# A change to a kernel

A Trainium2 kernel in raw Bass. Each change is traced through the code before it is run; then its result is given, and at the end why.

## The inputs

From the reference program:

~~~python
kernel_name = 'mk_conv_preact_d2_conv_nchw512_r4_75d9f8'
~~~

The reference program's inputs, by name, type and shape:

~~~text
x: float32 [32, 128, 28, 28]
L0_conv_weight: float32 [128, 128, 3, 3]
L0_conv_bias: float32 [128]
L0_conv_mask_weight: float32 [128]
L0_conv_filter: float32 [128, 1]
L1_conv_ln_w: float32 [128]
L1_conv_ln_b: float32 [128]
L1_conv_q_w: float32 [128, 128]
L1_conv_k_w: float32 [128, 128]
L1_conv_v_w: float32 [128, 128]
L1_conv_o_w: float32 [128, 128]
L1_conv_W1: float32 [8, 16, 16]
L1_conv_b1: float32 [8, 1, 16]
L1_conv_ttt_ln_w: float32 [8, 16]
L1_conv_ttt_ln_b: float32 [8, 16]
L1_conv_lr_w: float32 [8, 1, 128]
L1_conv_lr_b: float32 [8, 1, 1]
L1_conv_tok_idx_delta: float32 [16]
L1_conv_post_w: float32 [128]
L1_conv_post_b: float32 [128]
~~~

## The kernel

This version passes the check below. Parts that the changes do not touch are left out, as marked.

~~~python
from contextlib import ExitStack
import numpy as np
import concourse.bass as bass
from concourse import mybir
ALU = mybir.AluOpType
ACT = mybir.ActivationFunctionType
AX = mybir.AxisListType
F32 = mybir.dt.float32
F16 = mybir.dt.float16
B, C, H, W = 32, 128, 28, 28
HW = H * W
PH, PW = H + 2, W + 2
GN_CH = 4
NH, HD, CS = 8, 16, 16
GB = 8
NG = B // GB
# ... lines 17 to 21 left out
HALF = ROWS * W
RING = 24
FRONT = B - GB
CONV_SCALE = 256.0
W_SCALE = 256.0
STATE_SCALE = 16.0
ROUND = 12582912.0
PROJ = 3 * C + NH
# ... lines 30 to 37 left out
        self.sem, self.names = sem, names.split()
    def count(self, name, turn):
        return turn * len(self.names) + self.names.index(name) + 1
class Step:
    def __init__(self, sem):
        self.sem = sem
    def count(self, turn):
        return turn + 1
# ... lines 46 to 50 left out
    def count(self, turn):
        return (turn // len(self.sems) + 1) * self.each
# ... lines 53 to 55 left out
    def cut(self, shape, dt=F32):
        n = 1
        for d in shape:
            n *= d
        words = n if dt == F32 else n // 2
        piece = self.raw[:, self.at:self.at + words]
        self.at += words
        if dt != F32:
            piece = piece.bitcast(dt)
        if len(shape) == 1:
            return piece
        letters = "abcdefg"[:len(shape)]
        sizes = {k: d for k, d in zip(letters[1:], shape[1:])}
        return piece.rearrange(f"p ({' '.join(letters)}) -> p {' '.join(letters)}", **sizes)
def program(nc, x, convw, vecs, wqkvl, wo, rows, w1b1, gmat, ramp, ident, causal, blk, invtok, rope, out):
    ctx = ExitStack()
    with ctx:
        def sb(name, shape, dt=F32):
            return ctx.enter_context(nc.sbuf_tensor(name, shape, dt))
        def sem(name):
            return ctx.enter_context(nc.semaphore(name))
        def steps(name, names):
            return Steps(sem(name), names)
# ... lines 79 to 86 left out
        vec = sb("vec", [C, NVEC])
        row = sb("row", [128, NROW])
        rope_s = sb("rope_s", [128, 2, NCH, HD])
        ident_s = sb("ident_s", [128, 128])
        wo_s = sb("wo_s", [C, C])
        wo_p = sb("wo_p", [C, C])
        out_bias = sb("out_bias", [C, 1])
        bias = sb("bias", [128, PROJ])
        g2 = sb("g2", [128, C])
        blk16 = sb("blk16", [128, 128], F16)
        fold16 = sb("fold16", [128, CS], F16)
        tok = sb("tok", [128, CS])
        cmask = sb("cmask", [128, CS])
# ... lines 100 to 106 stand in the diff
        b16 = sb("b16", [128, GP, 2, 2, SC], F16)
        lssq = sb("lssq", [128, 2, GP])
        lstd = sb("lstd", [128, 2, GP])
        lrstd = sb("lrstd", [128, 2, GP])
        lgt = sb("lgt", [128, 3, 2, GP, NH])
        gate = sb("gate", [128, 3, 2, GP, NH])
        zs = sb("zs", [128, 4, GP * NH])
        m12 = sb("m12", [128, 2, GP * NH])
        osm = sb("osm", [128, 3, GP * NH])
        ost = sb("ost", [128, GP, 6])
        omv = sb("omv", [128, GP, 2])
        ostd = sb("ostd", [128, 2, GP])
        late = sb("late", [128, 20480])
        kqk = sb("kqk", [128, 3 * 4 * NH * GB * 2 * HD], F16)
        work = sb("work", [128, 13312])
        xres = late[:, 0:RING * HW].rearrange("c (b n) -> c b n", n=HW)
        second = Carver(late)
        mbd = second.cut([NG, NH, GB, CS, 2], F16)
        ktqt1 = second.cut([2, NG, NH, GB, CS, 2], F16)
        ktqt0 = second.cut([2, NG, NH, GB, CS, 2], F16)
# ... lines 127 to 130 left out
        blocks = kqk[:, :].rearrange("p (o g h b d a) -> p o g h b d a", o=3, g=NG, h=NH, b=GB, a=2)
# ... lines 132 to 145 left out
        conv = Carver(work)
        convw_s = late[:, RING * HW:RING * HW + 9 * C].rearrange("c (t o) -> c t o", o=C)
        convw16 = conv.cut([2, 9, C], F16)
        gx = conv.cut([4, HW])
        mk = conv.cut([HW])
        pad = conv.cut([2, 2, PH, PW], F16)
        xm = conv.cut([2, HW])
        xs32 = conv.cut([2, HW])
        xs16 = conv.cut([2, HW, 2], F16)
        gmat_s = conv.cut([C])
        ramp_s = conv.cut([2, H])
        bn = conv.cut([2, 2, 6])
        mv = conv.cut([B, 2])
        mv1 = conv.cut([2, 2])
        mean_off = conv.cut([B])
        cmb = conv.cut([B])
        gstd = conv.cut([B])
# ... lines 163 to 171 stand in the diff
        hl16 = scan.cut([2, 2, NG, C, 2], F16)
        nrm = scan.cut([3, SC])
        ra = scan.cut([2, SC])
        rb = scan.cut([2, SC])
        qk = scan.cut([2, SC])
        qo = scan.cut([6, SC])
        u = scan.cut([4, SC])
        kqt16 = scan.cut([2, NG, NH, CS, 2], F16)
        mc16 = scan.cut([NG * C, 2], F16)
# ... lines 181 to 190 left out
        assert conv.at <= 13312 and scan.at <= 13312
# ... lines 192 to 199 left out
        s_group = [sem(f"x_group_{q}_loaded") for q in range(NG)]
# ... lines 201 to 203 left out
        s_convw = sem("conv_weights_loaded")
        s_const = sem("constants_set")
        s_mwn = sem("mask_weight_prepared")
# ... lines 207 to 212 left out
        s_x2 = [sem(f"x2_group_{q}_stored") for q in range(NG)]
        s_xs = [sem(f"xs_buffer_{k}_stored") for k in range(2)]
        s_xs_early = sem("xs_first_half_landed")
        bn1 = steps("image_stats", "half0 half1 image aggr")
        gn_v = steps("group_norm_vector", "off sq var scale shift")
        gn_p = steps("group_norm_means", "mean var")
# ... lines 219 to 225 stand in the diff
        ev_v = steps("conv_added", "half0 half1 bn0 bn1 image aggr")
        xs_a = steps("image_scaled", "whole high")
        xs_p = step("image_low")
        xs_landed = landed("xs", 2, 2)
        xr_landed = landed("xr", 2, 2)
        y_stored = landed("y", 2)
# ... lines 232 to 292 left out
        post_root_done = step("post_root")
        post_inverse_done = step("post_inverse")
        post_norm_done = step("post_norm")
        post_turn_done = step("post_turn")
        post_copy_done = step("post_copy")
# ... lines 298 to 304 stand in the diff
            return xres[:, b % RING, :]
        def heads(ap):
            return ap.rearrange("p (h d) -> p h d", d=HD)
        def over_dims(ap):
            n = ap.shape[1]
            return ap.rearrange("p (h o) -> p h o", o=1).to_broadcast([128, n, HD])
        def over_pair(ap):
            return ap.rearrange("p (o c) -> p o c", o=1).to_broadcast([128, GP, C])
# ... lines 313 to 318 left out
        def scaled_at(b):
            q, i = (b - 2) // GB - 1, (b - 2) % GB
            if q < 0 or i > 5:
                return []
            return [GB * q + k for k in ([i] if i < 4 else [4 + 2 * (i - 4), 5 + 2 * (i - 4)])]
        @block.sync
        def _(sp):
            for dst, src in ((vec[:, :], vecs), (gmat_s, gmat), (ramp_s.rearrange("c a i -> c (a i)"), ramp)):
# ... lines 327 to 329 left out
            sp.dma_start(convw_s.rearrange("c t o -> c (t o)"), convw).then_inc(s_convw, 16)
            sp.wait_ge(s_first, 48)
            for dst, src in ((row[:, :], rows), (wo_s[:, :], wo), (wqkvl_s, wqkvl), (ident_s[:, :], ident),
# ... lines 333 to 338 left out
            def x2_store(q):
                sp.wait_ge(ev_v.sem, ev_v.count("half1", GB * q + GB - 1))
                at = (GB * q) % RING
                if q == NG - 1:
# ... lines 343 to 355 left out
            for b in range(B):
                if b % GB == 0 and b > 0:
                    x2_store(b // GB - 1)
                for i in scaled_at(b):
# ... lines 360 to 376 left out
            x2_store(NG - 1)
# ... lines 378 to 443 left out
                sp.wait_ge(y_stored.sem(NCH - 1 - k), y_stored.count(NCH - 1 - k))
        @block.gpsimd
        def _(pool):
            pool.memset(pad[:, :, :, :, :], 0.0).then_inc(s_const, 1)
            pool.memset(eps_s[:, 0:1], 1e-5).then_inc(s_const, 1)
# ... lines 449 to 456 stand in the diff
            def relu_low(b):
                pool.wait_ge(cv_s.sem, cv_s.count("high", b))
                pool.tensor_tensor(pad[:, b % 2, 1, 1:H + 1, 1:W + 1], xm[:, b % 2, :].rearrange("p (i j) -> p i j", j=W),
                                   pad[:, b % 2, 0, 1:H + 1, 1:W + 1], ALU.subtract).then_inc(cv_p.sem, 1)
            def scaled_low(b):
                pool.wait_ge(xs_a.sem, xs_a.count("high", b))
                pool.tensor_tensor(xs16[:, b % 2, :, 1], xs32[:, b % 2, :], xs16[:, b % 2, :, 0], ALU.subtract).then_inc(xs_p.sem, 1)
# ... lines 464 to 466 left out
            for b in range(B):
# ... lines 468 to 473 left out
                for i in scaled_at(b):
# ... lines 475 to 485 left out
            def o_sum_q(s):
                pool.wait_ge(o_scaled_done.sem, o_scaled_done.count(s))
                pool.wait_ge(q_out_done.sem, q_out_done.count(s))
                pool.tensor_tensor(oo, oo, qo[:, s % 6, :], ALU.add).then_inc(o_sum_q_done.sem, 1)
            @guard
            def w_low(s):
                c, p = s // 2, s % 2
                pool.wait_ge(w_high_done.sem, w_high_done.count(s))
                pool.tensor_tensor(w16[:, p, (c + 1) % 2, 1, :], wst[:, p, :], w16[:, p, (c + 1) % 2, 0, :],
                                   ALU.subtract).then_inc(w_low_done.sem, 1)
            @guard
            def b_low(s):
                c, p = s // 2, s % 2
                pool.wait_ge(b_high_done.sem, b_high_done.count(s))
                pool.tensor_tensor(b16[:, p, (c + 1) % 2, 1, :], bst[:, p, :], b16[:, p, (c + 1) % 2, 0, :],
                                   ALU.subtract).then_inc(b_low_done.sem, 1)
# ... lines 502 to 508 left out
            def g_hat(s):
                pool.wait_ge(g_scaled_done.sem, g_scaled_done.count(s))
                pool.wait_ge(target_done.sem, target_done.count(s))
                pool.tensor_tensor(gp[:, 0, :], gp[:, 0, :], u[:, s % 4, :], ALU.add).then_inc(g_hat_done.sem, 1)
# ... lines 513 to 517 left out
            def g_both(s):
                pool.wait_ge(g_centre_done.sem, g_centre_done.count(s))
                pool.wait_ge(g_along_done.sem, g_along_done.count(s))
                pool.tensor_tensor(gp[:, 0, :], gp[:, 0, :], gp[:, 1, :], ALU.subtract).then_inc(g_both_done.sem, 1)
            @guard
            def rope_sin(s):
# ... lines 524 to 529 left out
                for lo, other in ((0, 8), (8, 0)):
                    table = rope_s[:, 1, n, lo:lo + 8].rearrange("p (o d) -> p o d", o=1).to_broadcast([128, 2 * GP * NH, 8])
# ... lines 532 to 534 left out
            def rope_sum(s):
# ... lines 536 to 541 left out
                pool.tensor_tensor(qk.rearrange("p o c -> p (o c)"), ra.rearrange("p o c -> p (o c)"),
                                   rb.rearrange("p o c -> p (o c)"), ALU.add).then_inc(rope_sum_done.sem, 1)
            @guard
            def q_out(s):
# ... lines 546 to 548 left out
                pool.tensor_tensor(pair(qo[:, s % 6, :]), pair(qk[:, 0, :]), over_pair(row[:, R_B:R_B + C]), ALU.add).then_inc(q_out_done.sem, 1)
# ... lines 550 to 556 left out
            def target(s):
                pool.wait_ge(k_scaled_done.sem, k_scaled_done.count(s))
                pool.wait_ge(norm_done.sem, norm_done.count(s))
                pool.tensor_tensor(u[:, s % 4, :], u[:, s % 4, :], nrm[:, 2, :], ALU.subtract).then_inc(target_done.sem, 1)
# ... lines 561 to 590 left out
        def _(act):
            act.wait_ge(s_const, N_CONST)
            def gn_root(i, first, n):
                act.wait_ge(gn_p.sem, gn_p.count("var", i))
                act.activation(gstd[:, first:first + n], p_gn[:, B:B + n], ACT.Sqrt, bias=eps_s[:, 0:1]).then_inc(gn_s.sem, 1)
            def normalise(b):
# ... lines 597 to 606 stand in the diff
                act.wait_ge(cv_s.sem, cv_s.count("relu", b))
                if b >= 2:
                    act.wait_ge(cv_t.sem, cv_t.count("half1", b - 2))
# ... lines 610 to 616 stand in the diff
                               scale=gscale[:, b:b + 1]).then_inc(xs_a.sem, 1)
                act.wait_ge(xs_a.sem, xs_a.count("whole", b))
# ... lines 619 to 652 stand in the diff
            @guard
            def x_square(s):
                act.wait_ge(project_done.sem, project_done.count(s))
                if s >= 2:
                    act.wait_ge(ln_root_done.sem, ln_root_done.count(s - 2))
                for k in range(GP):
                    last = act.activation(p_j[k][:, 3 * C:4 * C], p_j[k][:, 3 * C:4 * C], ACT.Square, accum_out=lssq[:, s % 2, k:k + 1])
                last.then_inc(x_square_done.sem, 1)
            @guard
            def ln_root(s):
# ... lines 663 to 665 left out
                act.activation(lstd[:, s % 2, :], lssq[:, s % 2, :], ACT.Sqrt, bias=eps_s[:, 3:4],
                               scale=W_SCALE * W_SCALE / C).then_inc(ln_root_done.sem, 1)
            @guard
            def qk_high(s):
# ... lines 670 to 673 left out
                for o in range(2):
                    at = o if c % 2 == 1 else 1 - o
                    last = act.activation(hl16[:, c % 2, at, g:g + GP, :, 0], pair(qk[:, o, :]), ACT.Copy)
# ... lines 677 to 684 left out
            def turned_copy(s, o):
                g = GP * (s % 2)
                return act.activation(kqt16[:, o, g:g + GP, :, :, :].rearrange("p g h t a -> p g a (h t)"),
                                      p_kt[:, :].rearrange("p (g a n) -> p g a n", g=GP, a=2), ACT.Copy)
# ... lines 689 to 704 left out
            def m_high(c):
# ... lines 706 to 708 left out
                act.activation(mc16[:, :, 0], p_m[:, :], ACT.Copy).then_inc(m_high_done.sem, 1)
# ... lines 710 to 716 left out
            def z_root(s):
# ... lines 718 to 720 left out
                act.activation(zs[:, 1, :], zs[:, 0, :], ACT.Sqrt, bias=eps_s[:, 2:3], scale=1.0 / HD).then_inc(z_root_done.sem, 1)
            @guard
            def w_high(s):
# ... lines 724 to 727 left out
                act.activation(w16[:, p, (c + 1) % 2, 0, :], wst[:, p, :], ACT.Copy).then_inc(w_high_done.sem, 1)
            @guard
            def b_high(s):
# ... lines 731 to 734 left out
                act.activation(b16[:, p, (c + 1) % 2, 0, :], bst[:, p, :], ACT.Copy).then_inc(b_high_done.sem, 1)
            @guard
            def g_high(s):
# ... lines 738 to 741 left out
                act.activation(g16[:, s % 2, 0, :], gr, ACT.Copy).then_inc(g_high_done.sem, 1)
# ... lines 743 to 749 left out
            def o_root(s):
# ... lines 751 to 753 left out
                act.activation(osm[:, 1, :], osm[:, 0, :], ACT.Sqrt, bias=eps_s[:, 2:3], scale=1.0 / HD).then_inc(o_root_done.sem, 1)
            @guard
            def post_root(s):
# ... lines 757 to 759 left out
                act.activation(ostd[:, 0, :], omv[:, :, 1], ACT.Sqrt, bias=eps_s[:, 1:2]).then_inc(post_root_done.sem, 1)
            @guard
            def post_norm(s):
# ... lines 763 to 765 left out
                for k in range(GP):
                    last = act.activation(on[:, k * C:(k + 1) * C], oo[:, k * C:(k + 1) * C], ACT.Copy, scale=ostd[:, 1, k:k + 1])
                last.then_inc(post_norm_done.sem, 1)
            @guard
            def post_copy(s):
# ... lines 771 to 773 left out
                act.activation(ont, p_out[:, 0:SC], ACT.Copy).then_inc(post_copy_done.sem, 1)
# ... lines 775 to 779 left out
            def xr_load(c):
                if c == 0:
                    for q in range(NG):
                        act.wait_ge(s_x2[q], 16 if q == NG - 1 else 16 * GB)
# ... lines 784 to 826 left out
        def _(dve):
            def stats_half(b, h):
                dve.bn_stats(bn[:, 0, h, :], image_of(b)[:, h * HALF:(h + 1) * HALF]).then_inc(bn1.sem, 1)
            def stats_image(b):
                dve.wait_ge(bn1.sem, bn1.count("half1", b))
                dve.bn_aggr(mv1[:, 0, :], bn[:, 0, :, :].rearrange("c h k -> c (h k)")).then_inc(bn1.sem, 1)
            def stats_kept(b):
                dve.wait_ge(bn1.sem, bn1.count("image", b))
                dve.tensor_copy(mv[:, b, :], mv1[:, 0, :]).then_inc(bn1.sem, 1)
            def gn_centre(i, first, n):
                cols = slice(first, first + n)
                dve.wait_ge(gn_p.sem, gn_p.count("mean", i))
                dve.tensor_tensor(mean_off[:, cols], mv[:, cols, 0], p_gn[:, 0:n], ALU.subtract).then_inc(gn_v.sem, 1)
                dve.wait_ge(gn_v.sem, gn_v.count("off", i))
                dve.tensor_tensor(cmb[:, cols], mean_off[:, cols], mean_off[:, cols], ALU.mult).then_inc(gn_v.sem, 1)
                dve.wait_ge(gn_v.sem, gn_v.count("sq", i))
                dve.tensor_tensor(cmb[:, cols], cmb[:, cols], mv[:, cols, 1], ALU.add).then_inc(gn_v.sem, 1)
            def gn_scale(i, first, n):
                cols = slice(first, first + n)
                dve.wait_ge(gn_s.sem, gn_s.count(i))
                dve.reciprocal(gscale[:, cols], gstd[:, cols]).then_inc(gn_v.sem, 1)
                dve.wait_ge(gn_v.sem, gn_v.count("scale", i))
                dve.scalar_tensor_tensor(out=gshift[:, cols], in0=p_gn[:, 0:n], scalar=-1.0, in1=gscale[:, cols],
                                         op0=ALU.mult, op1=ALU.mult).then_inc(gn_v.sem, 1)
# ... lines 851 to 876 stand in the diff
                dve.reciprocal(cen[:, 4:5], cen[:, 3:4]).then_inc(cv_v.sem, 1)
            @when_image
            def mask_ratio(b):
                dve.wait_ge(cv_v.sem, cv_v.count("inv", b))
                dve.tensor_scalar(cen[:, 5:7], cen[:, 0:2], cen[:, 4:5], 1.0, ALU.mult, ALU.max).then_inc(cv_v.sem, 1)
# ... lines 882 to 912 stand in the diff
                dve.wait_ge(cv_p.sem, cv_p.count("mask", b))
                if b >= 2:
                    dve.wait_ge(cv_p.sem, cv_p.count("lo", b - 2))
                dve.scalar_tensor_tensor(out=xm[:, p, :], in0=mk, scalar=-1.0, in1=gx[:, b % 4, :],
                                         op0=ALU.max, op1=ALU.mult).then_inc(cv_v.sem, 1)
            def add_conv(b, h):
                dve.wait_ge(cv_t.sem, cv_t.count(f"half{h}", b))
                dve.wait_ge(cv_g.sem, cv_g.count("bias", b))
                part = image_of(b)[:, h * HALF:(h + 1) * HALF]
                dve.scalar_tensor_tensor(out=part, in0=p_conv[b % 2][h][:, 0:HALF], scalar=1.0 / CONV_SCALE, in1=part,
                                         op0=ALU.mult, op1=ALU.add).then_inc(ev_v.sem, 1)
            @when_image
# ... lines 925 to 927 left out
            @when_image
            def sum_image(b):
                dve.wait_ge(ev_v.sem, ev_v.count("bn1", b))
                dve.bn_aggr(mv1[:, 1, :], bn[:, 1, :, :].rearrange("c h k -> c (h k)")).then_inc(ev_v.sem, 1)
            @when_image
            def sum_kept(b):
                dve.wait_ge(ev_v.sem, ev_v.count("image", b))
                dve.tensor_copy(mv[:, b, :], mv1[:, 1, :]).then_inc(ev_v.sem, 1)
            dve.wait_ge(s_const, N_CONST)
            dve.wait_ge(s_first, 48)
# ... lines 938 to 945 stand in the diff
                    dve.wait_ge(bn1.sem, bn1.count("aggr", b - 1))
                stats_half(b, 0)
# ... lines 948 to 971 stand in the diff
                ins.then_inc(s_prep, 1)
                dve.wait_ge(s_prep, done[0])
            dve.wait_ge(s_tables, 16 * 9)
            prepared(dve.tensor_copy(blk16[:, :], blk_s))
            prepared(dve.tensor_tensor(tok[:, :], invtok_s, row[:, R_DELTA:R_DELTA + CS], ALU.add))
            prepared(dve.tensor_scalar(tok[:, :], tok[:, :], 0.0, None, ALU.max))
            prepared(dve.tensor_tensor(cmask[:, :], causal_s, tok[:, :], ALU.mult))
            prepared(dve.tensor_reduce(fold, ident_s[:, :].rearrange("p (b t) -> p t b", t=CS), AX.X, ALU.add))
# ... lines 980 to 982 left out
            prepared(dve.tensor_reduce(wmean, heads(w1f), AX.X, ALU.add))
            prepared(dve.tensor_scalar(wmean, wmean, 1.0 / HD, None, ALU.mult))
            prepared(dve.tensor_tensor(heads(w1f), heads(w1f), over_dims(wmean), ALU.subtract))
            for k, (state, scale) in enumerate(((wst, STATE_SCALE), (bst, STATE_SCALE / CS))):
                start = w1b1_s[:, k, :].rearrange("p (o c) -> p o c", o=1).to_broadcast([128, NG, C])
                prepared(dve.tensor_scalar(state[:, :, :].rearrange("p k (g c) -> p (k g) c", c=C), start, scale, None, ALU.mult))
            for state, halves in ((wst, w16), (bst, b16)):
                prepared(dve.tensor_copy(halves[:, :, 0, 0, :], state[:, :, :]))
                prepared(dve.tensor_tensor(halves[:, :, 0, 1, :], state[:, :, :], halves[:, :, 0, 0, :], ALU.subtract))
# ... lines 992 to 994 left out
            prepared(dve.tensor_scalar(ln_rep, ident_s[:, :], 0.0, vec[:, V_LNB:V_LNB + 1], ALU.mult, ALU.add))
            prepared(dve.tensor_scalar(mean_m, ident_s[:, :], 0.0, 1.0 / C, ALU.mult, ALU.add))
            prepared(dve.tensor_scalar(wa16[:, 3 * C:4 * C], ident_s[:, :], -1.0 / C, None, ALU.add))
            prepared(dve.tensor_scalar(wo_p[:, :], wo_s[:, :], vec[:, V_PW:V_PW + 1], None, ALU.mult))
            assert done[0] == N_PREP, done[0]
            def fold_weights():
# ... lines 1001 to 1007 left out
                folded(dve.tensor_copy(bias[:, 0:2 * C], p_y[:, 0:2 * C]))
                folded(dve.tensor_tensor(bias[:, 2 * C:3 * C], p_y[:, 2 * C:3 * C], ln_rep, ALU.subtract))
                folded(dve.tensor_tensor(bias[:, 3 * C:PROJ], p_y[:, 3 * C:PROJ], row[:, R_LRB:R_LRB + NH], ALU.add))
                folded(dve.tensor_tensor(whi, wc, p_x[0][:, 0:PROJ], ALU.subtract))
                folded(dve.tensor_scalar(wa16[:, 0:3 * C], whi[:, 0:3 * C], W_SCALE, None, ALU.mult))
                folded(dve.scalar_tensor_tensor(out=wb16[:, :], in0=whi[:, 0:3 * C], scalar=W_SCALE, in1=wa16[:, 0:3 * C],
                                                op0=ALU.mult, op1=ALU.subtract))
                folded(dve.tensor_scalar(wl16[:, 0, :], whi[:, 3 * C:PROJ], W_SCALE, None, ALU.mult))
                folded(dve.scalar_tensor_tensor(out=wl16[:, 1, :], in0=whi[:, 3 * C:PROJ], scalar=W_SCALE, in1=wl16[:, 0, :],
                                                op0=ALU.mult, op1=ALU.subtract))
                folded(dve.tensor_copy(out_bias[:, :], p_x[1][:, 0:1]))
                folded(dve.tensor_tensor(wo_p[:, :], wo_p[:, :], p_x[1][:, SC:SC + C], ALU.subtract))
                assert n[0] == N_FOLDED
            def image(b):
                i, q = b % GB, b // GB
                n, e = b + 2, b - 1
                turn = i == 4 and q < NG - 1
                second_turn = i == 1 and q > 0
                ahead = i < 4 and q < NG - 1
                c, d = GB * (q + 1) + 2 * i, GB * (q + 1) + 2 * i + 1
                if ahead and q + 1 < NG - 1:
# ... lines 1029 to 1067 stand in the diff
                add_conv(b, 1)
                if ahead:
# ... lines 1070 to 1078 stand in the diff
                    fold_weights()
            sum_half(B - 1, 0)
            sum_half(B - 1, 1)
# ... lines 1082 to 1089 stand in the diff
                dve.wait_ge(s_x2[1], 16 * GB)
                dve.wait_ge(s_x2[3], 16)
                dve.memset(ktqt1.rearrange("p o g h b t a -> p (o g h b t a)"), 0.0).then_inc(s_kt_zero[1], 1)
                dve.memset(mbd.rearrange("p g h b t a -> p (g h b t a)"), 0.0).then_inc(s_m_zero, 1)
            @guard
            def ln_inverse(s):
# ... lines 1096 to 1101 left out
            def norm(s):
# ... lines 1103 to 1107 left out
                for k in range(GP):
                    last = dve.scalar_tensor_tensor(out=nrm[:, :, k * C:(k + 1) * C], in0=p_j[k][:, 0:3 * C].rearrange("p (o c) -> p o c", c=C),
                                                    scalar=lrstd[:, s % 2, k:k + 1],
                                                    in1=bias[:, 0:3 * C].rearrange("p (o c) -> p o c", c=C), op0=ALU.mult, op1=ALU.add)
                last.then_inc(norm_done.sem, 1)
            @guard_chunk
            def rate_scaled(c):
# ... lines 1115 to 1118 left out
                for g in range(NG):
                    last = dve.scalar_tensor_tensor(out=lgt[:, c % 3, g // GP, g % GP, :], in0=p_m[:, g * NH:(g + 1) * NH],
                                                    scalar=lrstd[:, g // GP, g % GP:g % GP + 1], in1=bias[:, 3 * C:PROJ],
                                                    op0=ALU.mult, op1=ALU.add)
                last.then_inc(rate_scaled_done.sem, 1)
            @guard
            def rope_cos(s):
# ... lines 1126 to 1129 left out
                table = rope_s[:, 0, n, :].rearrange("p (o d) -> p o d", o=1).to_broadcast([128, 2 * GP * NH, HD])
# ... lines 1131 to 1133 left out
            def qk_low(s):
                c, g = s // 2, GP * (s % 2)
                dve.wait_ge(qk_high_done.sem, qk_high_done.count(s))
                for o in range(2):
                    at = o if c % 2 == 1 else 1 - o
                    last = dve.tensor_tensor(hl16[:, c % 2, at, g:g + GP, :, 1], pair(qk[:, o, :]),
                                             hl16[:, c % 2, at, g:g + GP, :, 0], ALU.subtract)
                last.then_inc(qk_low_done.sem, 1)
            @guard_chunk
            def m_mask(c):
                dve.wait_ge(k_dot_q_done.sem, k_dot_q_done.count(c))
                dve.scalar_tensor_tensor(out=heads(p_m[:, :]), in0=heads(p_m[:, :]), scalar=1.0,
                                         in1=cmask[:, :].rearrange("p (o c) -> p o c", o=1).to_broadcast([128, NG * NH, CS]),
                                         op0=ALU.add, op1=ALU.mult).then_inc(m_mask_done.sem, 1)
            @guard_chunk
            def m_low(c):
                dve.wait_ge(m_high_done.sem, m_high_done.count(c))
                dve.tensor_tensor(mc16[:, :, 1], p_m[:, :], mc16[:, :, 0],
                                  ALU.subtract).then_inc(m_low_done.sem, 1)
            @guard
            def z_sum(s):
# ... lines 1155 to 1157 left out
                dve.tensor_reduce(zs[:, 0, :], heads(sq), AX.X, ALU.add).then_inc(z_sum_done.sem, 1)
# ... lines 1159 to 1183 left out
            def g_means(s):
                dve.wait_ge(g_dot_done.sem, g_dot_done.count(s))
                dve.tensor_reduce(m12[:, :, :].rearrange("p a h -> p (a h)"),
                                  heads(gp.rearrange("p a c -> p (a c)")), AX.X, ALU.add).then_inc(g_means_done.sem, 1)
# ... lines 1188 to 1193 left out
            def g_centre(s):
                dve.wait_ge(g_means_done.sem, g_means_done.count(s))
                dve.scalar_tensor_tensor(out=heads(gp[:, 0, :]), in0=over_dims(m12[:, 0, :]), scalar=-1.0 / HD,
                                         in1=heads(gp[:, 0, :]), op0=ALU.mult, op1=ALU.add).then_inc(g_centre_done.sem, 1)
# ... lines 1198 to 1207 left out
            def g_low(s):
                dve.wait_ge(g_high_done.sem, g_high_done.count(s))
                dve.tensor_tensor(g16[:, s % 2, 1, :], gr, g16[:, s % 2, 0, :], ALU.subtract).then_inc(g_low_done.sem, 1)
            @guard
            def b_step(s):
# ... lines 1213 to 1216 left out
                dve.scalar_tensor_tensor(out=bst[:, p, :], in0=gr, scalar=tok[:, CS - 1:CS], in1=bst[:, p, :],
                                         op0=ALU.mult, op1=ALU.add).then_inc(b_step_done.sem, 1)
            @guard
            def w_step(s):
# ... lines 1221 to 1224 left out
                dve.scalar_tensor_tensor(out=wst[:, p, :], in0=p_x[p][:, SC:2 * SC], scalar=tok[:, CS - 1:CS], in1=wst[:, p, :],
                                         op0=ALU.mult, op1=ALU.add).then_inc(w_step_done.sem, 1)
            @guard
            def o_sum(s):
# ... lines 1229 to 1231 left out
                dve.tensor_reduce(osm[:, 0, :], heads(sqo), AX.X, ALU.add).then_inc(o_sum_done.sem, 1)
# ... lines 1233 to 1267 left out
            def final(s):
# ... lines 1269 to 1272 left out
                dve.scalar_tensor_tensor(out=part, in0=p_out[:, SC:2 * SC], scalar=out_bias[:, 0:1], in1=part,
                                         op0=ALU.add, op1=ALU.add).then_inc(final_done.sem, 1)
# ... lines 1275 to 1327 left out
        def _(pe):
            def gn_mean(i, first, n):
                pe.matmul(p_gn[:, 0:n], gmat_s, mv[:, first:first + n, 0], start=True, stop=True).then_inc(gn_p.sem, 1)
            def gn_var(i, first, n):
                pe.wait_ge(gn_v.sem, gn_v.count("var", i))
                pe.matmul(p_gn[:, B:B + n], gmat_s, cmb[:, first:first + n], start=True, stop=True).then_inc(gn_p.sem, 1)
            def conv_half(b, h):
# ... lines 1335 to 1338 left out
                for t in range(9):
                    r, c = h * ROWS + t // 3, t % 3
                    for j, (w, a) in enumerate(HL):
                        mm = pe.matmul(p_conv[b % 2][h][:, 0:HALF].rearrange("o (i j) -> o i j", j=W), convw16[:, w, t, :],
                                       pad[:, b % 2, a, r:r + ROWS, c:c + W], start=(t == 0 and j == 0), stop=(t == 8 and j == 2))
                mm.then_inc(cv_t.sem, 1)
            def fold_tables():
                pe.wait_ge(s_prep, N_PREP)
                pe.matmul(p_y[:, 0:PROJ], ln_rep, wg, start=True, stop=True).then_inc(s_fold, 1)
                pe.matmul(p_x[0][:, 0:PROJ], mean_m, wc, start=True, stop=True).then_inc(s_fold, 1)
# ... lines 1349 to 1357 stand in the diff
                i, q = b % GB, b // GB
# ... lines 1359 to 1380 stand in the diff
                return xs_in[:, (s // 2) % 2, first:first + GB, :, a].rearrange("c b t -> c (b t)")
            def k_block(c, g, h, a):
                return blocks[:, k_of[c % 2], g, h, :, :, a].rearrange("p b d -> p (b d)")
            def q_block(g, h, a):
                return blocks[:, 1, g, h, :, :, a].rearrange("p b d -> p (b d)")
# ... lines 1386 to 1404 left out
            def rate_project(c):
# ... lines 1406 to 1412 left out
                for g in range(NG):
# ... lines 1414 to 1441 left out
            def k_dot_q(c):
# ... lines 1443 to 1446 left out
                for g in range(NG):
# ... lines 1448 to 1539 left out
def _tables():
# ... lines 1541 to 1543 left out
    ramp = np.tile(np.arange(1, H + 1, dtype=f), (128, 2))
# ... lines 1545 to 1548 left out
    inv = (f(1) / f(10000.0) ** (np.arange(0, HD, 2, dtype=f) / f(HD))).astype(f)
    pos = (np.arange(NCH)[None, :] * CS + (p % CS)[:, None]).astype(f)
    fr = pos[:, :, None] * inv[None, None, :]
# ... lines 1552 to 1554 left out
def kernel(**inputs):
# ... lines 1556 to 1560 left out
    arrays = {
        "x": a["x"].reshape(B, C, HW),
        "convw": a[L0 + "weight"].reshape(C, C, 9).transpose(1, 2, 0).reshape(C, 9 * C),
        "vecs": np.stack([a[L0 + "bias"], a[L0 + "mask_weight"], a[L0 + "filter"].reshape(-1), a[L1 + "ln_w"],
# ... lines 1565 to 1567 left out
        "rows": np.concatenate([everywhere(a[L1 + n]) for n in ("ttt_ln_w", "ttt_ln_b", "lr_b", "tok_idx_delta")], 1),
# ... lines 1569 to 1573 left out
    order = ["x", "convw", "vecs", "wqkvl", "wo", "rows", "w1b1", "gmat", "ramp", "ident", "causal", "blk", "invtok", "rope"]
# ... lines 1575 to 1582 left out
    return r.results[0]["out_y"].reshape(B, C, H, W)
~~~

## The check

Each version is built for the chip and then run in the instruction-level simulator with its race detector on. The run must end, and the outputs must be finite and agree with the reference within bounds. A version can fail by a data race, a semaphore race, a deadlock, NaN or inf, wrong values, a read of memory that it has not written, or a refusal by the build. The simulator fills memory that was never written with NaN and refuses most reads of bytes that still belong to an earlier tile.

## Change 1, to the kernel above

~~~diff
--- before.py
+++ after.py
@@ -100,7 +100,7 @@
         wa16 = sb("wa16", [C, 4 * C], F16)
         wb16 = sb("wb16", [C, 3 * C], F16)
         wl16 = sb("wl16", [C, 2, NH], F16)
-        eps_s = sb("eps_s", [128, 4])
+        eps_s = sb("eps_s", [128, 5])
         wst = sb("wst", [128, GP, SC])
         bst = sb("bst", [128, GP, SC])
         w16 = sb("w16", [128, GP, 2, 2, SC], F16)
@@ -163,9 +163,9 @@
         gscale = conv.cut([B])
         gshift = conv.cut([B])
         mwn = conv.cut([1])
-        rc = conv.cut([2, H])
-        rcw = conv.cut([2, H])
-        cen = conv.cut([8])
+        ramp_r = conv.cut([2, H])
+        tot = conv.cut([4])
+        cen = conv.cut([9])
         ab = conv.cut([2, 2, H])
         scan = Carver(work)
         xs_in = scan.cut([2, B, CS, 2], F16)
@@ -219,7 +219,8 @@
         gn_s = step("group_norm_root")
         cv_g = steps("image_normalised", "gx bias")
         cv_s = steps("conv_scalar", "relu high")
-        cv_v = steps("conv_mask_vector", "rows cols weigh moment total floor inv ratio magic round dist absd row_part col_part masked")
+        cv_v = steps("conv_mask_vector", "rows cols floor inv ratio magic dist masked")
+        cv_m = steps("conv_mask_scalar", "absd row_part col_part")
         cv_p = steps("conv_pool", "mask lo")
         cw = steps("conv_weights_split", "high low")
         cv_t = steps("conv_products", "half0 half1")
@@ -298,7 +299,7 @@
         out_project_done = step("out_project")
         final_done = step("final")
         block = ctx.enter_context(nc.Block())
-        N_CONST = 5
+        N_CONST = 6
         N_PREP = 23
         N_FOLDED = 11
         def image_of(b):
@@ -449,8 +450,9 @@
             pool.memset(eps_s[:, 1:2], 1e-6).then_inc(s_const, 1)
             pool.memset(eps_s[:, 2:3], 1e-6 * STATE_SCALE * STATE_SCALE).then_inc(s_const, 1)
             pool.memset(eps_s[:, 3:4], 1e-5 * W_SCALE * W_SCALE).then_inc(s_const, 1)
+            pool.memset(eps_s[:, 4:5], 1.0).then_inc(s_const, 1)
             def mask_sum(b):
-                pool.wait_ge(cv_v.sem, cv_v.count("col_part", b))
+                pool.wait_ge(cv_m.sem, cv_m.count("col_part", b))
                 a = ab[:, b % 2, 0, :].rearrange("p (i o) -> p i o", o=1).to_broadcast([C, H, W])
                 c = ab[:, b % 2, 1, :].rearrange("p (o j) -> p o j", o=1).to_broadcast([C, H, W])
                 pool.tensor_tensor(mk.rearrange("p (i j) -> p i j", j=W), a, c, ALU.add).then_inc(cv_p.sem, 1)
@@ -597,10 +599,18 @@
                 if b >= 4:
                     act.wait_ge(cv_v.sem, cv_v.count("masked", b - 4))
                 act.activation(gx[:, b % 4, :], image_of(b), ACT.Identity, bias=gshift[:, b:b + 1],
-                               scale=gscale[:, b:b + 1]).then_inc(cv_g.sem, 1)
+                               scale=gscale[:, b:b + 1], accum_out=tot[:, b % 4:b % 4 + 1]).then_inc(cv_g.sem, 1)
             def add_bias(b):
                 act.wait_ge(cv_g.sem, cv_g.count("gx", b))
                 act.activation(image_of(b), image_of(b), ACT.Identity, bias=vec[:, V_BIAS:V_BIAS + 1]).then_inc(cv_g.sem, 1)
+            def mask_parts(b):
+                p = b % 2
+                act.wait_ge(cv_v.sem, cv_v.count("dist", b))
+                flat = ab[:, p, :, :].rearrange("c a i -> c (a i)")
+                act.activation(flat, flat, ACT.Abs).then_inc(cv_m.sem, 1)
+                act.wait_ge(cv_m.sem, cv_m.count("absd", b))
+                act.activation(ab[:, p, 0, :], ab[:, p, 0, :], ACT.Identity, bias=eps_s[:, 4:5], scale=mwn[:, 0:1]).then_inc(cv_m.sem, 1)
+                act.activation(ab[:, p, 1, :], ab[:, p, 1, :], ACT.Copy, scale=mwn[:, 0:1]).then_inc(cv_m.sem, 1)
             def relu(b):
                 act.wait_ge(cv_v.sem, cv_v.count("masked", b))
                 act.activation(xm[:, b % 2, :], xm[:, b % 2, :], ACT.Relu).then_inc(cv_s.sem, 1)
@@ -610,7 +620,7 @@
                 act.activation(pad[:, b % 2, 0, 1:H + 1, 1:W + 1], xm[:, b % 2, :].rearrange("p (i j) -> p i j", j=W),
                                ACT.Copy).then_inc(cv_s.sem, 1)
             def scaled(b):
-                act.wait_ge(gn_v.sem, gn_v.count("shift", 7 if b >= 3 * GB else 2 * (b // GB) + 2))
+                act.wait_ge(gn_v.sem, gn_v.count("shift", 8 if b >= 3 * GB else 2 * (b // GB) + 3))
                 if b >= 2:
                     act.wait_ge(xs_p.sem, xs_p.count(b - 2))
                 act.activation(xs32[:, b % 2, :], image_of(b), ACT.Identity, bias=gshift[:, b:b + 1],
@@ -619,34 +629,40 @@
                 if b >= 2:
                     act.wait_ge(s_xs[b % 2], 16 * (b // 2))
                 act.activation(xs16[:, b % 2, :, 0], xs32[:, b % 2, :], ACT.Copy).then_inc(xs_a.sem, 1)
-            gn_root(0, 0, GB)
+            gn_root(0, 0, 2)
             act.wait_ge(gn_v.sem, gn_v.count("shift", 0))
             normalise(0)
+            normalise(1)
+            act.wait_ge(s_convw, 16)
+            act.activation(convw16[:, 0, :, :], convw_s, ACT.Copy, scale=CONV_SCALE).then_inc(cw.sem, 1)
+            mask_parts(0)
             add_bias(0)
-            normalise(1)
+            mask_parts(1)
+            relu(0)
             add_bias(1)
+            relu(1)
+            gn_root(1, 2, GB - 2)
+            act.wait_ge(gn_v.sem, gn_v.count("shift", 1))
             normalise(2)
             add_bias(2)
-            act.wait_ge(s_convw, 16)
-            act.activation(convw16[:, 0, :, :], convw_s, ACT.Copy, scale=CONV_SCALE).then_inc(cw.sem, 1)
-            relu(0)
-            relu(1)
             for b in range(B):
                 i, q = b % GB, b // GB
                 if b + 3 < B:
                     if (b + 3) % GB == 0:
-                        act.wait_ge(gn_v.sem, gn_v.count("shift", 2 * ((b + 3) // GB) - 1))
+                        act.wait_ge(gn_v.sem, gn_v.count("shift", 2 * ((b + 3) // GB)))
                     normalise(b + 3)
                     add_bias(b + 3)
                 if i == 4 and q < NG - 1:
-                    gn_root(2 * q + 1, GB * (q + 1), GB)
+                    gn_root(2 * q + 2, GB * (q + 1), GB)
                 if i == 1 and q > 0:
-                    gn_root(2 * q, GB * (q - 1), GB)
+                    gn_root(2 * q + 1, GB * (q - 1), GB)
+                if b + 2 < B:
+                    mask_parts(b + 2)
+                for k in scaled_at(b):
+                    scaled(k)
                 if b + 2 < B:
                     relu(b + 2)
-                for k in scaled_at(b):
-                    scaled(k)
-            gn_root(7, GB * (NG - 1), GB)
+            gn_root(8, GB * (NG - 1), GB)
             for b in range(B - GB, B):
                 scaled(b)
             act.wait_ge(s_prep, N_PREP)
@@ -851,26 +867,26 @@
             def when_image(f):
                 return lambda b, *h: f(b, *h) if 0 <= b < B else None
             @when_image
-            def mask_sums(b):
+            def mask_rows(b):
                 img2 = gx[:, b % 4, :].rearrange("c (i j) -> c i j", j=W)
+                prod = mk.rearrange("c (i j) -> c i j", j=W)
                 dve.wait_ge(cv_g.sem, cv_g.count("gx", b))
                 if b >= 1:
-                    dve.wait_ge(cv_v.sem, cv_v.count("moment", b - 1))
-                dve.tensor_reduce(rc[:, 0, :], img2, AX.X, ALU.add).then_inc(cv_v.sem, 1)
-                dve.tensor_reduce(rc[:, 1, :], img2.rearrange("c i j -> c j i"), AX.X, ALU.add).then_inc(cv_v.sem, 1)
+                    dve.wait_ge(cv_v.sem, cv_v.count("masked", b - 1))
+                dve.scalar_tensor_tensor(out=prod, in0=img2, scalar=1.0,
+                                         in1=ramp_s[:, 0, :].rearrange("c (i o) -> c i o", o=1).to_broadcast([C, H, W]),
+                                         op0=ALU.mult, op1=ALU.mult, accum_out=cen[:, 0:1]).then_inc(cv_v.sem, 1)
             @when_image
-            def mask_weigh(b):
-                dve.wait_ge(cv_v.sem, cv_v.count("cols", b))
-                dve.tensor_tensor(rcw, rc, ramp_s, ALU.mult).then_inc(cv_v.sem, 1)
-            @when_image
-            def mask_moment(b):
-                dve.wait_ge(cv_v.sem, cv_v.count("weigh", b))
-                dve.tensor_reduce(cen[:, 0:2], rcw, AX.X, ALU.add).then_inc(cv_v.sem, 1)
-                dve.tensor_reduce(cen[:, 2:3], rc[:, 0, :], AX.X, ALU.add).then_inc(cv_v.sem, 1)
+            def mask_cols(b):
+                img2 = gx[:, b % 4, :].rearrange("c (i j) -> c i j", j=W)
+                prod = mk.rearrange("c (i j) -> c i j", j=W)
+                dve.wait_ge(cv_v.sem, cv_v.count("rows", b))
+                dve.scalar_tensor_tensor(out=prod, in0=img2, scalar=1.0,
+                                         in1=ramp_s[:, 1, :].rearrange("c (o j) -> c o j", o=1).to_broadcast([C, H, W]),
+                                         op0=ALU.mult, op1=ALU.mult, accum_out=cen[:, 1:2]).then_inc(cv_v.sem, 1)
             @when_image
             def mask_floor(b):
-                dve.wait_ge(cv_v.sem, cv_v.count("total", b))
-                dve.tensor_scalar(cen[:, 3:4], cen[:, 2:3], 1e-9, None, ALU.max).then_inc(cv_v.sem, 1)
+                dve.tensor_scalar(cen[:, 3:4], tot[:, b % 4:b % 4 + 1], 1e-9, None, ALU.max).then_inc(cv_v.sem, 1)
             @when_image
             def mask_inverse(b):
                 dve.wait_ge(cv_v.sem, cv_v.count("floor", b))
@@ -882,31 +898,15 @@
             @when_image
             def mask_magic(b):
                 dve.wait_ge(cv_v.sem, cv_v.count("ratio", b))
-                dve.tensor_scalar(cen[:, 0:2], cen[:, 5:7], float(H), ROUND, ALU.min, ALU.add).then_inc(cv_v.sem, 1)
-            @when_image
-            def mask_round(b):
-                dve.wait_ge(cv_v.sem, cv_v.count("magic", b))
-                dve.tensor_scalar(cen[:, 5:7], cen[:, 0:2], ROUND, None, ALU.subtract).then_inc(cv_v.sem, 1)
+                dve.tensor_scalar(cen[:, 7:9], cen[:, 5:7], float(H), ROUND, ALU.min, ALU.add).then_inc(cv_v.sem, 1)
             @when_image
             def mask_dist(b):
-                dve.wait_ge(cv_v.sem, cv_v.count("round", b))
+                dve.wait_ge(cv_v.sem, cv_v.count("magic", b))
                 if b >= 2:
                     dve.wait_ge(cv_p.sem, cv_p.count("mask", b - 2))
-                dve.tensor_tensor(ab[:, b % 2, :, :], ramp_s,
-                                  cen[:, 5:7].rearrange("c (a o) -> c a o", o=1).to_broadcast([C, 2, H]),
+                dve.tensor_tensor(ab[:, b % 2, :, :], ramp_r,
+                                  cen[:, 7:9].rearrange("c (a o) -> c a o", o=1).to_broadcast([C, 2, H]),
                                   ALU.subtract).then_inc(cv_v.sem, 1)
-            @when_image
-            def mask_absd(b):
-                dve.wait_ge(cv_v.sem, cv_v.count("dist", b))
-                flat = ab[:, b % 2, :, :].rearrange("c a i -> c (a i)")
-                dve.scalar_tensor_tensor(out=flat, in0=flat, scalar=-1.0, in1=flat, op0=ALU.mult,
-                                         op1=ALU.max).then_inc(cv_v.sem, 1)
-            @when_image
-            def mask_parts(b):
-                p = b % 2
-                dve.wait_ge(cv_v.sem, cv_v.count("absd", b))
-                dve.tensor_scalar(ab[:, p, 0, :], ab[:, p, 0, :], mwn[:, 0:1], 1.0, ALU.mult, ALU.add).then_inc(cv_v.sem, 1)
-                dve.tensor_scalar(ab[:, p, 1, :], ab[:, p, 1, :], mwn[:, 0:1], None, ALU.mult).then_inc(cv_v.sem, 1)
             @when_image
             def masked(b):
                 p = b % 2
@@ -938,8 +938,9 @@
             dve.tensor_scalar(mwn, vec[:, V_FILT:V_FILT + 1], 1.0, -2.0 / (H - 1), ALU.is_equal, ALU.mult).then_inc(s_mwn, 1)
             dve.wait_ge(s_mwn, 1)
             dve.tensor_tensor(mwn, mwn, vec[:, V_MW:V_MW + 1], ALU.mult).then_inc(s_mwn, 1)
-            dve.wait_ge(s_mwn, 2)
-            for b in range(GB):
+            dve.tensor_scalar(ramp_r, ramp_s, ROUND, None, ALU.add).then_inc(s_mwn, 1)
+            dve.wait_ge(s_mwn, 3)
+            def stats_first(b):
                 if b % 2 == 0:
                     dve.wait_ge(s_pair[0][b // 2], 16)
                 if b >= 1:
@@ -948,24 +949,33 @@
                 stats_half(b, 1)
                 stats_image(b)
                 stats_kept(b)
-            gn_centre(0, 0, GB)
-            gn_scale(0, 0, GB)
-            for b in range(2):
-                mask_sums(b)
-                mask_weigh(b)
-                mask_moment(b)
+            def mask_point(b):
+                mask_rows(b)
+                mask_cols(b)
                 mask_floor(b)
                 mask_inverse(b)
                 mask_ratio(b)
                 mask_magic(b)
-                mask_round(b)
                 mask_dist(b)
-                mask_absd(b)
-                mask_parts(b)
-                masked(b)
+            stats_first(0)
+            stats_first(1)
+            gn_centre(0, 0, 2)
+            gn_scale(0, 0, 2)
+            mask_point(0)
+            stats_first(2)
             dve.wait_ge(cw.sem, cw.count("high", 0))
             dve.scalar_tensor_tensor(out=convw16[:, 1, :, :], in0=convw_s, scalar=CONV_SCALE,
                                      in1=convw16[:, 0, :, :], op0=ALU.mult, op1=ALU.subtract).then_inc(cw.sem, 1)
+            masked(0)
+            mask_point(1)
+            stats_first(3)
+            stats_first(4)
+            masked(1)
+            stats_first(5)
+            stats_first(6)
+            stats_first(7)
+            gn_centre(1, 2, GB - 2)
+            gn_scale(1, 2, GB - 2)
             done = [0]
             def prepared(ins):
                 done[0] += 1
@@ -1029,39 +1039,34 @@
                     dve.wait_ge(s_group[q + 1], 16)
                 if ahead and q + 1 == NG - 1:
                     dve.wait_ge(s_pair[1][i], 16)
-                mask_sums(n)
+                mask_rows(n)
                 if ahead:
                     dve.wait_ge(bn1.sem, bn1.count("aggr", c - 1))
                     stats_half(c, 0)
-                mask_weigh(n)
+                mask_cols(n)
+                mask_floor(n)
+                mask_inverse(n)
                 if ahead:
                     stats_half(c, 1)
-                mask_moment(n)
+                mask_ratio(n)
                 sum_half(e, 0)
-                mask_floor(n)
+                mask_magic(n)
                 sum_half(e, 1)
-                mask_inverse(n)
+                mask_dist(n)
                 if ahead:
                     stats_image(c)
-                mask_ratio(n)
                 sum_image(e)
-                mask_magic(n)
                 if ahead:
                     stats_kept(c)
-                mask_round(n)
                 sum_kept(e)
-                mask_dist(n)
                 if ahead:
                     dve.wait_ge(bn1.sem, bn1.count("aggr", c))
                     stats_half(d, 0)
-                mask_absd(n)
-                if ahead:
                     stats_half(d, 1)
-                mask_parts(n)
                 if turn:
-                    gn_centre(2 * q + 1, GB * (q + 1), GB)
+                    gn_centre(2 * q + 2, GB * (q + 1), GB)
                 if second_turn:
-                    gn_centre(2 * q, GB * (q - 1), GB)
+                    gn_centre(2 * q + 1, GB * (q - 1), GB)
                 add_conv(b, 0)
                 if ahead:
                     stats_image(d)
@@ -1070,9 +1075,9 @@
                     stats_kept(d)
                 masked(n)
                 if turn:
-                    gn_scale(2 * q + 1, GB * (q + 1), GB)
+                    gn_scale(2 * q + 2, GB * (q + 1), GB)
                 if second_turn:
-                    gn_scale(2 * q, GB * (q - 1), GB)
+                    gn_scale(2 * q + 1, GB * (q - 1), GB)
             for b in range(B):
                 image(b)
                 if b == 5:
@@ -1082,8 +1087,8 @@
             sum_image(B - 1)
             sum_kept(B - 1)
             dve.wait_ge(ev_v.sem, ev_v.count("aggr", B - 1))
-            gn_centre(7, GB * (NG - 1), GB)
-            gn_scale(7, GB * (NG - 1), GB)
+            gn_centre(8, GB * (NG - 1), GB)
+            gn_scale(8, GB * (NG - 1), GB)
             def zero_late():
                 dve.wait_ge(xs_a.sem, xs_a.count("whole", B - 1))
                 dve.wait_ge(s_x2[0], 16 * GB)
@@ -1349,9 +1354,9 @@
                 pe.matmul(p_x[1][:, 0:1], wo_s[:, :], vec[:, V_PB:V_PB + 1], start=True, stop=True).then_inc(s_fold, 1)
                 pe.matmul(p_x[1][:, SC:SC + C], mean_m, wo_p[:, :], start=True, stop=True).then_inc(s_fold, 1)
             pe.wait_ge(s_first, 48)
-            pe.wait_ge(bn1.sem, bn1.count("aggr", GB - 1))
-            gn_mean(0, 0, GB)
-            gn_var(0, 0, GB)
+            pe.wait_ge(bn1.sem, bn1.count("aggr", 1))
+            gn_mean(0, 0, 2)
+            gn_var(0, 0, 2)
             pe.wait_ge(cw.sem, cw.count("low", 0))
             pe.wait_ge(s_const, N_CONST)
             for b in range(B):
@@ -1359,22 +1364,27 @@
                 turn = i == 4 and q < NG - 1
                 second_turn = i == 1 and q > 0
                 conv_half(b, 0)
+                if b == 0:
+                    pe.wait_ge(bn1.sem, bn1.count("aggr", GB - 1))
+                    gn_mean(1, 2, GB - 2)
                 if turn:
                     pe.wait_ge(bn1.sem, bn1.count("aggr", GB * (q + 2) - 1))
-                    gn_mean(2 * q + 1, GB * (q + 1), GB)
+                    gn_mean(2 * q + 2, GB * (q + 1), GB)
                 if second_turn:
                     pe.wait_ge(ev_v.sem, ev_v.count("aggr", GB * q - 1))
-                    gn_mean(2 * q, GB * (q - 1), GB)
+                    gn_mean(2 * q + 1, GB * (q - 1), GB)
                 conv_half(b, 1)
+                if b == 0:
+                    gn_var(1, 2, GB - 2)
                 if turn:
-                    gn_var(2 * q + 1, GB * (q + 1), GB)
+                    gn_var(2 * q + 2, GB * (q + 1), GB)
                 if second_turn:
-                    gn_var(2 * q, GB * (q - 1), GB)
+                    gn_var(2 * q + 1, GB * (q - 1), GB)
                 if b == 2:
                     fold_tables()
             pe.wait_ge(ev_v.sem, ev_v.count("aggr", B - 1))
-            gn_mean(7, GB * (NG - 1), GB)
-            gn_var(7, GB * (NG - 1), GB)
+            gn_mean(8, GB * (NG - 1), GB)
+            gn_var(8, GB * (NG - 1), GB)
             pe.wait_ge(s_folded, N_FOLDED)
             def tokens(s, k, a):
                 first = (GP * (s % 2) + k) * GB
~~~

### Trace

1. The hunks, in order.
- `eps_s` grows to 5 columns.
- `rc`, `rcw` and `cen[8]` become `ramp_r[2,H]`, `tot[4]` and `cen[9]`.
- `cv_v` has 8 names, and a new `cv_m` has 3. `N_CONST` goes from 5 to 6, with a memset of `eps_s[:,4:5]`. `mask_sum` waits on `cv_m`.
- `normalise` writes `tot[b%4]` by `accum_out`, and ACT gains `mask_parts`.
- `scaled` waits for a later `shift` turn. The ACT prologue and loop are reordered.
- DVE takes moments by two products into `mk` with `accum_out` in `cen`. Floor, magic and dist change; round, absd and parts leave DVE.
- `ramp_r` is prepared, and `s_mwn` reaches 3.
- The DVE prologue splits group 0 of the norm into turns (0,2) and (2,6). The DVE loop is reordered.
- PE gains a turn at b=0, and all later turns shift by one.

2. Space and constants. The carve went from 56+56+8=120 words to 56+4+9=69, so `work` shrinks. `eps_s` grows by 4 bytes, which is small. Increments of `s_const` are pad plus five `eps_s` columns, which is 6. ACT waits for `N_CONST` before anything else, so column 4 is written before its read as a bias.

3. `cv_g` numbering. `count("gx",b)`=2b+1 and `count("bias",b)`=2b+2, but the prologue now increments in the order gx0, gx1, bias0, bias1. Does `add_conv(0)`, waiting for 2, run before bias0? The value 2 is indeed reached by gx1. However, DVE issued `mask_rows(1)` earlier, and it waits for 3. That needs all three of gx0, gx1 and bias0, so bias0 is complete before `add_conv(0)`.
- `mask_rows(0)` waits for 1, which is gx0.
- `add_bias(0)` waits for 1, and `add_bias(1)` waits for 3, which includes gx1.
- All increments come from ACT, whose queue the Trainium skill gives as strict FIFO, so no other increment can stand in.
- From image 2 the sequence is 5, 6, 7 and so on, in the named order.

4. Can the wait for 3 deadlock? bias0 comes after `convw16` high and `mask_parts(0)`. The latter needs dist 0, which `mask_point(0)` on DVE gives before its wait for `cw`. DVE then needs cw high from ACT, and `masked(0)` needs `mask_sum(0)`, fed by `mask_parts(0)`. ACT does bias0, and `mask_rows(1)` passes. ACT then waits for dist 1, which comes from the same `mask_point(1)`. `relu(0)` needs masked 0, already issued.

`masked(1)` waits for `cv_p` count 3. The Pool order is left out, but with mask0, lo0, mask1 or mask0, mask1, lo0, value 3 needs only `relu(0)` and `mask_parts(1)`, both ahead of `relu(1)`. No cycle appears.

5. PE at b=0. `conv_half(0,0)` needs `relu(0)` and weights. PE then waits for bn1 aggr 7. DVE reaches `stats_first(7)` after `masked(1)`, which does not need PE. `gn_mean(1)` lets `gn_centre(1)` run. `gn_var(1)` follows `conv_half(0,1)`. ACT, past `relu(1)`, roots, and `gn_scale(1)` completes. ACT then normalises image 2. This closes.

Does `gn_mean(1)` overwrite `p_gn[:,0:2]` while `gn_scale(0)` reads it? ACT waited for shift 0 before `normalise(0)`, and PE starts the convolution on pad data that descends from it. The old read is over. `gn_var(1)` likewise follows root 0, which `gn_scale(0)` awaited.

6. Turn numbers. On all engines: 0 and 1 in the prologue, 2 at b=4, 3 at b=9, 4 at 12, 5 at 17, 6 at 20, 7 at 25, 8 at the end. `normalise(8)` at b=5 waits for shift 2, and at b=13 for shift 4. `scaled` of group 0 waits for 0+3=3, of group 2 for 7, and of group 3 for 8. Each is the second-turn result for that group.

7. `cv_v` order is rows, cols, floor, inv, ratio, magic, dist, masked. Both `mask_point` and `image` emit it so, with `mask_point(1)` after `masked(0)`. `mask_floor` has no wait: does it read `tot` too soon? `mask_rows(b)` earlier on DVE waited for `cv_g` gx b, whose instruction writes `tot`. It writes `cen[3]`, last read by inverse b-1, which precedes masked b-1. `mask_ratio` waits for inv, whose count also covers rows and cols. `tot[b%4]` is rewritten by `normalise(b+4)`, which waits for masked b.

8. `mk` has three writers. `mask_rows(b)` waits for `masked(b-1)`, the last reader. `mask_cols` waits for rows. `mask_sum(b)` waits for col_part b, whose ACT predecessor waited for dist b, hence rows and cols. `masked(b)` waits for cv_p mask. `mask_rows(b+1)` waits for masked b. Ordered throughout.

9. `ab`: `mask_dist(b)` waits for mask b-2. ACT waits for dist, does Abs, waits for absd, then scales both halves. Pool waits for col_part, which counts row_part too. `mwn` was finished on DVE under `s_mwn` 3 before dist, so ACT's pointer read is ordered. `ramp_r` is under that wait as well; its source `ramp_s` is under `s_first` 48.

10. Arithmetic. `ROUND` is 1.5·2^23, where fp32 spacing is 1. `ramp_r` is exact, `cen[7:9]` is the rounded ratio plus `ROUND`, and the difference equals the former one. Identity gives mwn·|d|+1 and Copy gives mwn·|d|, the old values. Abs sits in every ACT set, by the Trainium skill's activation page. Row and column products use the ramp along i and j respectively, summing to the old moments. The sum order changes, which could move a ratio sitting at a half; that is a rare small shift. `x_square` uses ACT `accum_out` as a fresh sum without zeroing, so `tot` is a sum. That the DVE product's `accum_out` adds rather than using `op1` is not shown; the Trainium skill does not say.

11. ACT loop: `scaled` now precedes `relu(b+2)`. At b=14 it does k=4,5, waiting for xs_p of 2 and 3, from earlier iterations; at b=15 k=6,7 wait for 4 and 5. At b=10 it waits for shift 3. `gn_scale(3)` in `image(9)` needs masked 11, which needs `mask_parts(11)`, issued at ACT b=9 after `gn_root(3)`. That root needs PE's `gn_var(3)`, fed by `gn_centre(3)`, placed before `add_conv(9,0)` and `masked(11)`. No cycle.

12. Loop in steady state, b=20: `mask_rows(22)` needs gx 22 from ACT b=19. `sum_half(19,·)` follows `add_conv(19)`. ACT's `mask_parts(22)` waits for dist, which DVE issues before needing col_part through masked. `stats_half(d,0)` still follows aggr c. At b=30 and 31 the mask calls vanish by `when_image` and `b + 2 < B`.

13. Weighing. No ordering fault or cycle was found. The riskiest access is `add_conv(0)` on image 0 under the displaced `cv_g` count, closed by the `cv_g` wait of 3 in `mask_rows(1)`. What remains is the meaning of `accum_out` on DVE and the rounding of a ratio near a half. The forecast is a pass.

Verdict before the run: it passes the check (chance of passing: 85 in 100).

### Result

The version passed the check. It also gave the right result on a Trainium2 chip.

## Why change 1 passed

A near version failed with a data race:

~~~text
RaceCondition: Single-core race (core 0)
WRITE(work) without proper synchronization with prior op WRITE(work) which is DVE instruction #17, but this WRITE is only synchronized with DVE instructions through #16.
[cut]
~~~

From that version to this one:

~~~diff
--- before.py
+++ after.py
@@ -868,5 +868,5 @@
                 return lambda b, *h: f(b, *h) if 0 <= b < B else None
             @when_image
-            def mask_sums(b):
+            def mask_rows(b):
                 img2 = gx[:, b % 4, :].rearrange("c (i j) -> c i j", j=W)
                 prod = mk.rearrange("c (i j) -> c i j", j=W)
@@ -877,4 +877,9 @@
                                          in1=ramp_s[:, 0, :].rearrange("c (i o) -> c i o", o=1).to_broadcast([C, H, W]),
                                          op0=ALU.mult, op1=ALU.mult, accum_out=cen[:, 0:1]).then_inc(cv_v.sem, 1)
+            @when_image
+            def mask_cols(b):
+                img2 = gx[:, b % 4, :].rearrange("c (i j) -> c i j", j=W)
+                prod = mk.rearrange("c (i j) -> c i j", j=W)
+                dve.wait_ge(cv_v.sem, cv_v.count("rows", b))
                 dve.scalar_tensor_tensor(out=prod, in0=img2, scalar=1.0,
                                          in1=ramp_s[:, 1, :].rearrange("c (o j) -> c o j", o=1).to_broadcast([C, H, W]),
@@ -946,5 +951,6 @@
                 stats_kept(b)
             def mask_point(b):
-                mask_sums(b)
+                mask_rows(b)
+                mask_cols(b)
                 mask_floor(b)
                 mask_inverse(b)
@@ -1034,9 +1040,10 @@
                 if ahead and q + 1 == NG - 1:
                     dve.wait_ge(s_pair[1][i], 16)
-                mask_sums(n)
-                mask_floor(n)
+                mask_rows(n)
                 if ahead:
                     dve.wait_ge(bn1.sem, bn1.count("aggr", c - 1))
                     stats_half(c, 0)
+                mask_cols(n)
+                mask_floor(n)
                 mask_inverse(n)
                 if ahead:
~~~

The place that could most easily have broken is the shared scratch `prod`, a view of `mk` in `work`. `mask_rows` and `mask_cols` both run on DVE and both write the whole of it with `out=prod`, keeping only their sums, in `cen[:, 0:1]` and `cen[:, 1:2]`. What keeps it right is `dve.wait_ge(cv_v.sem, cv_v.count("rows", b))` at the head of `mask_cols`.

The near version issued the two products back to back in `mask_sums`, without that wait. Its message reports a WRITE(work) against a prior WRITE(work), DVE instruction #17, when the later write is synchronised only through #16. It does not name the pair; likely #17 is the row product of image 0 and the later write its column product. They overlap in `mk`, so order in the DVE queue did not satisfy the checker.

The deciding rule, that a DVE write overlapping an earlier DVE write must be synchronised with it (here by a wait), comes from the message. The Trainium skill says that the DVE drain is not a data-visibility fence, measured there for read after write. The products in `mk` are never read before `mask_sum` overwrites them, so harm on a chip from the near version is doubtful; not run.

The other uses of `mk` are ordered by the `masked` wait in `mask_rows`, the `col_part` wait in `mask_sum` and the `cv_p` mask wait in `masked`.

The trace in hindsight. The deciding step is 8: "`mask_cols` waits for rows" is the line whose absence made the near version race. Step 13 nevertheless named the `cv_g` count as the riskiest access.

Step 6 is false in "On all engines: 0 and 1 in the prologue": on PE only turn 0 is there; `gn_mean(1, 2, GB - 2)` and `gn_var(1, 2, GB - 2)` run inside the loop at b=0, as step 5 had it. Its other turn numbers recount correctly. Step 2 is false in "so `work` shrinks": the tensor stays `sb("work", [128, 13312])`, and only the part that the `conv` carve uses shrinks, by 51 words.

Step 4 rested partly on a left-out Pool order and step 10 left the meaning of DVE's `accum_out` open. The pass and the right chip result settle, for these inputs, that it gives the needed sums and that no ratio near a half spoils the output.

To carry over. When a change makes consecutive DVE instructions write the same scratch only to obtain their `accum_out`, check that the second is synchronised with the first, by a wait or an explicit drain, even though nobody reads the scratch between them.
